# A change to a kernel

A Trainium2 kernel in raw Bass. Each change is traced through the code before it is run; then its result is given, and at the end why.

## The inputs

The reference program's inputs, by name, type and shape:

~~~text
x: float32 [2, 64, 1024]
ctx_4096: float32 [2, 1024, 1024]
L0_xattn_x1_scale: float32 [1]
L0_xattn_x1_zp: float32 [1]
L0_xattn_x2_scale: float32 [1]
L0_xattn_x2_zp: float32 [1]
L0_attn_wq: float32 [1024, 1024]
L0_attn_bq: float32 [1024]
L0_attn_wk: float32 [1024, 256]
L0_attn_bk: float32 [256]
L0_attn_wv: float32 [1024, 256]
L0_attn_bv: float32 [256]
L0_ffn_A: float32 [64, 16, 1024]
L0_ffn_B: float32 [64, 1024, 16]
L0_ffn_Wr: float32 [64, 1024]
L1_xattn_affine_w: float32 [16]
L1_xattn_affine_b: float32 [1]
L1_attn_Wq: float32 [1024, 1024]
L1_attn_Wk: float32 [1024, 256]
L1_attn_Wv: float32 [1024, 256]
L1_attn_Wo: float32 [1024, 1024]
L1_ffn_route_w: float32 [8, 1024]
L1_ffn_A: float32 [8, 16, 1024]
L1_ffn_Bw: float32 [8, 1024, 16]
~~~

## The kernel

This version passes the check below. Parts that the changes do not touch are left out, as marked.

~~~python
from contextlib import ExitStack
import numpy as np
import concourse.bass as bass
from concourse import mybir
F32 = mybir.dt.float32
BF16 = mybir.dt.bfloat16
U32 = mybir.dt.uint32
ALU = mybir.AluOpType
ACT = mybir.ActivationFunctionType
AX = mybir.AxisListType
P = 128
NB = 2
S = 64
D = 1024
KT = D // P
HALF = 512
H, KV, DH = 32, 8, 32
DKV = KV * DH
NPTS = 1024
NN = 16
TILES = NB * NPTS // P
PTP = 64
KROWS = 24
LO, HI = 128, 8
EXPERTS, RANK = 64, 16
EXP1 = 8
SCALING0 = 2.0
QMAX = 255.0
QMID = 128.0
MAGIC = 12582912.0
EPS = 1e-5
ATTN_SCALE = float(1.0 / np.sqrt(np.float32(DH)))
LOWEST = -3.0e38
U8 = mybir.dt.uint8
PAIRS = TILES // 2
GROUPS = ((0, 8), (8, 12), (12, 14), (14, 16))
LOW_BANK = (7, 7, 4, 5)
MASKED = -1.0e30
NORM_OF = (0, 1, 2, 4, 5)
C_ID, C_COS, C_SIN, C_MASK, C_IOTA, C_PCOL, C_SELJ, C_SELK = 0, 128, 160, 192, 256, 264, 265, 273
C_ALL = 289
def shape_constants():
# ... lines 43 to 48 left out
    c[:, C_COS:C_COS + DH] = np.tile(np.cos(ang), (1, 2))
# ... lines 50 to 59 left out
def build(nc, A, out):
    with ExitStack() as ctx:
        sems = {}
        def sem(name):
            if name not in sems:
                sems[name] = ctx.enter_context(nc.semaphore(name))
            return sems[name]
        def sb(name, shape, dt=F32):
            return ctx.enter_context(nc.sbuf_tensor(name, shape, dt))
# ... lines 69 to 73 left out
        xn = sb("xn", [P, D])
        xnT = sb("xnT", [P, D])
        bufX = sb("bufX", [P, 2048])
        bufY = sb("bufY", [P, 2048])
        bufZ = sb("bufZ", [P, 1280])
        vsb = sb("vsb", [P, NB, DKV])
# ... lines 80 to 89 left out
        smx = sb("smx", [P, H])
        sden = sb("sden", [P, H])
# ... lines 92 to 97 left out
        rt = sb("rt", [P, 6 * EXPERTS])
# ... lines 99 to 105 left out
        ident = cst[:, C_ID:C_ID + P]
        cosb = cst[:, C_COS:C_COS + DH]
        sinb = cst[:, C_SIN:C_SIN + DH]
        maskb = cst[:, C_MASK:C_MASK + S]
# ... lines 110 to 112 left out
        r1, r2, d1, d2, ss = (sc2[:, i:i + 1] for i in range(5))
        pair = [ctx.enter_context(nc.psum_tensor(n, [P, NPTS], F32)) for n in ("dist_ps", "pair1", "pair2", "pair3")]
        dist_ps = pair[0]
        bank = [pair[i // 2][:, (i % 2) * HALF:(i % 2 + 1) * HALF] for i in range(8)]
        c2 = arc[:, :].bitcast(BF16).rearrange("p (b k n) -> p b k n", b=NB, k=KT)
        BT = arc[:, :].rearrange("p (c n) -> p c n", c=KT)
        Wo = arc[:, :].rearrange("p (k n) -> p k n", k=KT)
        AT = ard[:, :].rearrange("p (k n) -> p k n", k=KT)
        Wq1 = ard[:, :].rearrange("p (k n) -> p k n", k=KT)
        W0 = are[:, :].rearrange("p (k n) -> p k n", k=KT)
        Wkv1 = are[:, 8192:12288].rearrange("p (k n) -> p k n", k=KT)
        LOb = [are[:, 0:8192].bitcast(BF16), ring[:, :].bitcast(BF16)]
        a1raw = are[:, 8192:9216]
        b1raw = are[:, 9216:10240].rearrange("p (k i r) -> p k i r", k=EXP1, i=8)
        rwraw = are[0:EXP1, 10240:11264]
        wrraw = ard[0:EXPERTS, 0:1024]
        slot = [ring[:, 2048 * i:2048 * i + 2048] for i in range(4)]
        bias = bufY[0:1, 0:1536]
        c1T = xnT[:, :].bitcast(BF16).rearrange("p (k b m) -> p k b m", k=KT, b=NB)
        xnTk = xnT[:, :].rearrange("p (k m) -> p k m", k=KT)
        qT = bufZ[:, 0:1024].rearrange("p (c m) -> p c m", c=8)
        kTt = bufZ[:, 1024:1280].rearrange("p (a m) -> p a m", a=2)
        PT = bufX[:, :].rearrange("p (r c m) -> p r c m", r=4, c=4)
        BT1 = knn_d[:, :]
        permuted = [(are if u < 4 else ring)[:, 1024 * (u % 4):1024 * (u % 4) + 1024] for u in range(8)] + [bperm[:, :]]
        knn_L = knn_rows[0:KROWS, 0:NPTS].bitcast(BF16).rearrange("r (b n) -> r b n", b=NB)
        knn_R = knn_rows[0:KROWS, NPTS:2 * NPTS].bitcast(BF16).rearrange("r (b n) -> r b n", b=NB)
        w = NB * NPTS // PTP
        pts = bufX[0:PTP, 0:3 * w].rearrange("p (q m) -> p q m", q=3)
        left = bufX[0:PTP, 3 * w:6 * w].rearrange("p (q m) -> p q m", q=3)
        ptp = bufX[0:PTP, 6 * w:11 * w].bitcast(BF16)[:, 0:9 * w].rearrange("p (t q m) -> p t q m", t=3, q=3)
        xyp = bufX[0:PTP, 11 * w:16 * w].bitcast(BF16).rearrange("p (t q m) -> p t q m", t=5, q=2)
        sqp = bufX[0:PTP, 16 * w:18 * w].bitcast(BF16)[:, 0:3 * w].rearrange("p (t m) -> p t m", t=3)
        w1T = knn_rows[:, 0:KT * (EXP1 + P)].rearrange("p (k n) -> p k n", k=KT)
        def layer_weights(l):
            if l == 0:
                return (lambda k, h: W0[:, k, h * HALF:(h + 1) * HALF], lambda k: W0[:, k, D:D + DKV],
                        lambda k: W0[:, k, D + DKV:D + 2 * DKV])
            return (lambda k, h: Wq1[:, k, h * HALF:(h + 1) * HALF], lambda k: Wkv1[:, k, 0:DKV],
                    lambda k: Wkv1[:, k, DKV:2 * DKV])
        ctx_v = A["ctx_4096"].rearrange("b (k p) n -> b p k n", p=P)
        out_v = out.rearrange("b s d -> (b s) d")
        xy_scratch = nc.dram_tensor("xy_scratch", (5, 2 * NB, NPTS), BF16, kind="Internal").ap()
        sq_scratch = nc.dram_tensor("sq_scratch", (3, NB, NPTS), BF16, kind="Internal").ap()
        lo_scratch = nc.dram_tensor("lo_scratch", (NB, P, P), BF16, kind="Internal").ap()
        block = ctx.enter_context(nc.Block())
        @block.sync
        def _(sp):
            def load(dst, src, name):
                sp.dma_start(dst, src).then_inc(sem(name), 16)
# ... lines 163 to 165 left out
            def load_ctx(i):
                if i >= 4:
                    sp.wait_ge(sem("c2_ready"), i - 3)
                b, kp = i // 4, i % 4
                load(slot[i % 4].rearrange("p (k n) -> p k n", k=2), ctx_v[b, :, 2 * kp:2 * kp + 2, :], f"ld_ctx{i}")
            load_ctx(0)
            sp.wait_ge(sem("parts_ready"), 3)
            sp.dma_start(xy_scratch.rearrange("t r (p i) -> p (t r) i", p=PTP),
                         xyp.rearrange("p t c (b i) -> p (t c b) i", b=NB)).then_inc(sem("parts_out"), 16)
            sp.dma_start(sq_scratch.rearrange("t r (p i) -> p (t r) i", p=PTP),
                         sqp.rearrange("p t (b i) -> p (t b) i", b=NB)).then_inc(sem("parts_out"), 16)
            load_ctx(1)
            sp.wait_ge(sem("knn_rows_set"), 2)
# ... lines 179 to 194 left out
            for i in range(4):
                sp.wait_ge(sem("prep_filled"), 4 * i + 4)
                load(slot[i].rearrange("p (k n) -> p k n", k=16),
                     A["L0_ffn_B"].rearrange("k (p i) r -> p k (i r)", i=8)[:, 16 * i:16 * i + 16, :], f"ld_b{i}")
            sp.wait_ge(sem("qkv_done"), 1)
            load(a1raw, A["L1_ffn_A"].rearrange("e r d -> (e r) d"), "ld_f1")
            load(b1raw.rearrange("p k i r -> p k (i r)"), A["L1_ffn_Bw"].rearrange("k (p i) r -> p k (i r)", i=8), "ld_f1")
            load(rwraw, A["L1_ffn_route_w"], "ld_f1")
            def low_rows(i):
                t0, t1 = GROUPS[i]
                b, r = t0 // 8, slice((t0 % 8) * NN, (t0 % 8) * NN + (t1 - t0) * NN)
                sp.wait_ge(sem("loT_ready"), i + 1)
                sp.dma_start(lo_scratch[b, r, :], loT[0:(t1 - t0) * NN, i, :]).then_inc(sem("flat_done"), 16)
                sp.wait_ge(sem("flat_done"), 16 * (i + 1))
                sp.wait_ge(sem("prep_filled"), 24 + 8 * b)
                for q in range(t0 // 2, t1 // 2):
                    c = q % 4
                    load(LOb[b][:, 4096 * c:4096 * c + 4096],
                         lo_scratch[b, 32 * c:32 * c + 32, :].rearrange("p n -> (p n)").partition_broadcast(P), f"row_done{q}")
# ... lines 214 to 228 left out
        def _(pe):
            mm, tp = nc.tensor.matmul, nc.tensor.transpose
            def dist(t):
                b, u, n4 = t // 8, (t // 4) % 2, t % 4
                if t == 0:
                    pe.wait_ge(sem("ld_knn"), 8 * 16)
                if t:
                    pe.wait_ge(sem("dist_free"), t)
                q = knn_L[:, b, :].rearrange("r (u i n) -> r u n i", u=2, n=4)[:, u, n4, :]
                for h in range(2):
                    m = mm(bank[h][:, :], q, knn_R[:, b, h * HALF:(h + 1) * HALF], start=True, stop=True)
                m.then_inc(sem("dist_ready"), 1)
            def transpose_x(n):
                for h in range(2):
                    pe.wait_ge(sem("xn_ready"), 2 * NORM_OF[n] + h + 1)
                    for k in range(4 * h, 4 * h + 4):
                        m = tp(bank[2 + h][:, (k % 4) * P:(k % 4 + 1) * P], xn[:, k * P:(k + 1) * P], ident)
                    m.then_inc(sem("xnT_filled"), 1)
# ... lines 247 to 261 left out
            def preps(first, n, banks, at=()):
                for i in range(n):
                    if i in at:
                        dist(at[i])
                    if i >= len(banks):
                        pe.wait_ge(sem("prep_evac"), first + i - len(banks) + 1)
                    prep(first + i, banks[i % len(banks)])
            def transpose_q(l):
                pe.wait_ge(sem("rope_done"), 3 * l + 2)
                for h in range(2):
                    for c in range(4):
                        m = tp(bank[2 + h][:, c * P:(c + 1) * P], bufX[:, (4 * h + c) * P:(4 * h + c + 1) * P], ident)
                    m.then_inc(sem("qT_filled"), 1)
            def transpose_k(l):
                pe.wait_ge(sem("rope_done"), 3 * l + 3)
                for a in range(2):
                    m = tp(bank[6][:, a * P:(a + 1) * P], bufX[:, D + a * P:D + (a + 1) * P], ident)
                m.then_inc(sem("kT_filled"), 1)
            def qkv(l, at):
                wq, wk, wv = layer_weights(l)
                groups = [(bank[4], lambda k: wq(k, 0), 0, HALF, "q_filled", "ld_wq"),
                          (bank[5], lambda k: wq(k, 1), HALF, HALF, "q_filled", "ld_wq"),
                          (bank[6][:, 0:DKV], wk, D, DKV, "k_filled", "ld_wk"),
                          (bank[7][:, 0:DKV], wv, D + DKV, DKV, "qkv_done", "ld_wv")]
                for g, (o, w, k0, n, filled, loaded) in enumerate(groups):
                    if l == 0:
                        mm(o, onesr[:, :], bias[:, k0:k0 + n], start=True, stop=False)
                    pe.wait_ge(sem(loaded), 16 * (l + 1))
                    for k in range(KT):
                        if (g, k) in at:
                            dist(at[g, k])
                        if l and (g, k) == (3, 0):
                            transpose_q(l)
                        if l and (g, k) == (3, 5):
                            transpose_k(l)
                        m = mm(o, xnTk[:, k, :], w(k), start=(l == 1 and k == 0), stop=(k == KT - 1))
                    m.then_inc(sem(filled), 1)
            def transpose_low(i):
                t0, t1 = GROUPS[i]
                pe.wait_ge(sem("lo_ready"), i + 1)
                tp(bank[LOW_BANK[i]][0:(t1 - t0) * NN, 0:P], lof[:, t0 * NN:t1 * NN], ident).then_inc(sem("loT_filled"), 1)
            def transpose_heads(n):
                pe.wait_ge(sem("heads_ready"), n + 1)
                for i in range(4):
                    c = 4 * (i // 2) + 2 * n + i % 2
                    m = tp(bank[6 + n][:, i * P:(i + 1) * P], xn[:, c * P:(c + 1) * P], ident)
                m.then_inc(sem("oT_filled"), 1)
            def attention(l, at, prep_a, prep_b):
                qkv(l, at)
                if prep_a:
                    pe.wait_ge(sem("ld_wr"), 16)
                    for k in range(KT):
                        m = tp(bank[4][:, k * EXPERTS:(k + 1) * EXPERTS], wrraw[:, k * P:(k + 1) * P],
                               ident[0:EXPERTS, 0:EXPERTS])
                    m.then_inc(sem("wrT_filled"), 1)
                    preps(*prep_a, {2: 7})
                    pe.wait_ge(sem("prep_evac"), prep_a[0] + prep_a[1])
                if l == 0:
                    transpose_q(l)
                    transpose_k(l)
                pe.wait_ge(sem("qkT_ready"), 3 * (l + 1))
                def scores(r):
                    for a in range(2):
                        for j in range(4):
                            for b in range(NB):
                                m = mm(bank[2 + r][S * b:S * b + S, (4 * a + j) * S:(4 * a + j + 1) * S],
                                       qT[32 * r:32 * r + 32, 4 * a + j, S * b:S * b + S],
                                       kTt[32 * r:32 * r + 32, a, S * b:S * b + S], start=True, stop=True)
                    m.then_inc(sem("scores_filled"), 1)
                def probs_transposed(r):
                    pe.wait_ge(sem("probs_ready"), 4 * l + r + 1)
                    for c in range(4):
                        m = tp(bank[2 + r][:, c * P:(c + 1) * P], bufY[:, r * HALF + c * P:r * HALF + (c + 1) * P], ident)
                    m.then_inc(sem("PT_filled"), 1)
                if l == 0:
                    dist(8)
                for r in range(3):
                    scores(r)
                if l == 0:
                    scores(3)
                    pe.wait_ge(sem("v_ready"), 4)
                    preps(*prep_b, {4: 9})
                    probs_transposed(0)
                    pe.wait_ge(sem("prep_evac"), prep_b[0] + prep_b[1])
                else:
                    probs_transposed(0)
                    scores(3)
                pe.wait_ge(sem("v_ready"), 4 * (l + 1))
                for r in range(4):
                    if r < 3:
                        probs_transposed(r + 1)
                    pe.wait_ge(sem("PT_ready"), 4 * l + r + 1)
                    for c in range(4):
                        g = 4 * (c // 2) + r
                        o = (2 * g + c % 2) * DH
                        for dup in range(2):
                            for b in range(NB):
                                m = mm(bank[(2 if r // 2 else 6) + dup][S * b:S * b + S, o:o + DH],
                                       PT[S * dup:S * dup + S, r, c, S * b:S * b + S],
                                       vsb[S * dup:S * dup + S, b, g * DH:(g + 1) * DH], start=True, stop=True)
                    if r % 2:
                        m.then_inc(sem("attn_filled"), 1)
                    if l and r == 2:
                        transpose_heads(0)
                    if l == 0 and r == 0:
                        dist(10)
            pe.wait_ge(sem("ld_cst"), 16)
            dist(0)
            transpose_x(0)
            pe.wait_ge(sem("xnT_ready"), 4)
            for i in range(8):
                b = i // 4
                if i == 2:
                    dist(1)
                pe.wait_ge(sem("c2_ready"), i + 1)
                for k in range(2 * (i % 4), 2 * (i % 4) + 2):
                    for h in range(2):
                        m = mm(bank[4 + 2 * b + h][:, :], c1T[:, k, b, :], c2[:, b, k, h * HALF:(h + 1) * HALF],
                               start=(k == 0), stop=(k == KT - 1))
                if i % 4 == 3:
                    m.then_inc(sem("xattn0_filled"), 1)
            dist(2)
# ... lines 384 to 447 left out
            for p in range(PAIRS):
                b = p // 4
                pe.wait_ge(sem("onehot_ready"), p + 1)
                if p >= 4:
                    pe.wait_ge(sem("picked"), p - 3)
                for g in (2 * p, 2 * p + 1):
                    for kk in range(NN):
                        blk = (g % 8) * NN + kk
                        for part in range(3):
                            m = mm(bank[g % 8][:, kk * 32:(kk + 1) * 32], LOb[b][:, blk * P:(blk + 1) * P],
                                   tpart[:, part, 32 * b:32 * b + 32], start=(part == 0), stop=(part == 2))
                m.then_inc(sem("gather_filled"), 1)
            R = bufY[:, 0:D].rearrange("p (u m j) -> p u j m", u=2, j=4)
            for u in range(2):
                pe.wait_ge(sem("picked"), PAIRS if u else PAIRS - 2)
                for j in range(4):
                    m = tp(bank[j // 2][:, (j % 2) * 256 + u * P:(j % 2) * 256 + (u + 1) * P], R[:, u, j, :], ident)
                    if u and j % 2:
                        m.then_inc(sem("mixed_filled"), 1)
            transpose_x(3)
            pe.wait_ge(sem("xnT_ready"), 10)
            attention(1, {}, None, None)
            transpose_heads(1)
            pe.wait_ge(sem("ld_wo"), 16)
            for h in range(2):
                for i, c in enumerate((0, 1, 4, 5, 2, 3, 6, 7)):
                    if h == 0 and i % 4 == 0:
                        pe.wait_ge(sem("oT_ready"), i // 4 + 1)
                    m = mm(bank[4 + h][:, :], xnTk[:, c, :], Wo[:, c, h * HALF:(h + 1) * HALF],
                           start=(i == 0), stop=(i == KT - 1))
                m.then_inc(sem("wo_filled"), 1)
            transpose_x(4)
            pe.wait_ge(sem("xnT_ready"), 12)
            for k in range(KT):
                m = mm(bank[6][:, 0:EXP1 + P], xnTk[:, k, :], w1T[:, k, :], start=(k == 0), stop=(k == KT - 1))
            m.then_inc(sem("h1_filled"), 1)
            pe.wait_ge(sem("wh_ready"), 1)
            tp(bank[7][:, 0:P], xn[:, 0:P], ident).then_inc(sem("whT_filled"), 1)
            pe.wait_ge(sem("whT_ready"), 1)
            for h in range(2):
                mm(bank[4 + h][:, :], xnTk[:, 0, :], BT1.rearrange("p (i q) -> p i q", i=8)[:, :, 64 * h:64 * h + 64],
                   start=True, stop=True).then_inc(sem("ffn1_filled"), 1)
        @block.scalar
        def _(act):
            cp = nc.scalar.copy
            def scale_ctx(i):
                act.wait_ge(sem(f"ld_ctx{i}"), 16)
                nc.scalar.activation(slot[i % 4], slot[i % 4], ACT.Relu, bias=z2, scale=r2)\
                    .then_inc(sem("ctx_scaled"), 1)
            def permute(u):
                if u < 8:
                    if u % 2 == 0:
                        act.wait_ge(sem(f"ld_b{u // 2}"), 16)
                    src = slot[u // 2][:, 1024 * (u % 2):1024 * (u % 2) + 1024].rearrange("p (k i r) -> p i k r", k=8, i=8)
                else:
                    src = b1raw.rearrange("p k i r -> p i k r")
                cp(permuted[u].rearrange("p (i k r) -> p i k r", i=8, k=8), src).then_inc(sem("perm_ready"), 1)
            def evac_preps(first, n, banks):
                for i in range(n):
                    g, bk = first + i, banks[i % len(banks)]
                    act.wait_ge(sem("prep_filled"), g + 1)
                    s, j = (g // 4) % 4, g % 4
                    if g < 16:
                        dst = AT[:, 2 * j:2 * j + 2, 256 * s:256 * s + 256]
                        src = bank[bk][:, :].rearrange("p (k n) -> p k n", k=2)
                    else:
                        dst = BT[:, 2 * s + j // 2, (j % 2) * HALF:(j % 2 + 1) * HALF]
                        src = bank[bk][:, :]
                    cp(dst, src).then_inc(sem("prep_evac"), 1)
            def attention(l, prep_a, prep_b):
                if prep_a:
                    act.wait_ge(sem("wrT_filled"), 1)
                    cp(wrT[:, :, :].rearrange("p k e -> p (k e)"), bank[4][:, :]).then_inc(sem("wrT_ready"), 1)
                    evac_preps(*prep_a)
                def evac_v():
                    act.wait_ge(sem("qkv_done"), l + 1)
                    for b in range(NB):
                        for dup in range(2):
                            cp(vsb[S * dup:S * dup + S, b, :], bank[7][S * b:S * b + S, 0:DKV]).then_inc(sem("v_ready"), 1)
                if l == 0:
                    evac_v()
                for h in range(2):
                    act.wait_ge(sem("qT_filled"), 2 * l + h + 1)
                    cp(bufZ[:, h * HALF:(h + 1) * HALF], bank[2 + h][:, :]).then_inc(sem("qkT_ready"), 1)
                act.wait_ge(sem("kT_filled"), l + 1)
                cp(bufZ[:, D:D + 2 * P], bank[6][:, 0:2 * P]).then_inc(sem("qkT_ready"), 1)
                if l:
                    evac_v()
                def exponentials(r):
                    act.wait_ge(sem("scores_shifted"), 4 * l + r + 1)
                    p = bufY[:, r * HALF:(r + 1) * HALF]
                    nc.scalar.activation(p, p, ACT.Exp, scale=ATTN_SCALE).then_inc(sem("probs_ready"), 1)
                def evac_probs(r):
                    act.wait_ge(sem("PT_filled"), 4 * l + r + 1)
                    cp(bufX[:, r * HALF:(r + 1) * HALF], bank[2 + r][:, :]).then_inc(sem("PT_ready"), 1)
                exponentials(0)
                exponentials(1)
                if l == 0:
                    exponentials(2)
                    evac_preps(*prep_b)
                    exponentials(3)
                    for r in range(4):
                        evac_probs(r)
                else:
                    for r in range(2):
                        evac_probs(r)
                        exponentials(2 + r)
                    evac_probs(2)
                    evac_probs(3)
            def load(dst, src, name):
                act.dma_start(dst, src).then_inc(sem(name), 16)
            load(x[:, :], A["x"].rearrange("b s d -> (b s) d"), "ld_x")
            for i, n in enumerate(("L0_xattn_x1_scale", "L0_xattn_x1_zp", "L0_xattn_x2_scale", "L0_xattn_x2_zp")):
# ... lines 561 to 564 left out
            for n, (o, w) in (("L0_attn_bq", (0, D)), ("L0_attn_bk", (D, DKV)), ("L0_attn_bv", (D + DKV, DKV))):
                load(bufY[0:1, o:o + w], A[n].unsqueeze(0), "ld_bias")
            act.wait_ge(sem("scal_ready"), 5)
            scale_ctx(0)
            scale_ctx(1)
            act.wait_ge(sem("c1T_ones"), 1)
            for h in range(2):
                act.wait_ge(sem("xnT_filled"), h + 1)
                for b in range(NB):
                    src = bank[2 + h][:, :].rearrange("p (k m) -> p k m", k=4)[:, :, S * b:S * b + S]
                    cp(c1T[:, 4 * h:4 * h + 4, b, S * b:S * b + S], src).then_inc(sem("xnT_ready"), 1)
            for i in range(2, 8):
                scale_ctx(i)
            for b in range(NB):
                act.wait_ge(sem("xattn0_filled"), b + 1)
                o, s = S * b, S * (1 - b)
                for h in range(2):
                    nc.scalar.activation(bufX[o:o + S, h * HALF:(h + 1) * HALF], bank[4 + 2 * b + h][s:s + S, :],
                                         ACT.Copy, scale=sc2[s:s + S, 2:3]).then_inc(sem("colsum_ready"), 1)
            act.wait_ge(sem("xattn0_filled"), 2)
            def evac_stage(n):
                for h in range(2):
                    act.wait_ge(sem("xnT_filled"), 2 * n + h + 1)
                    cp(xnT[:, h * HALF:(h + 1) * HALF], bank[2 + h][:, :]).then_inc(sem("xnT_ready"), 1)
            evac_stage(1)
            attention(0, (0, 8, (2, 3)), (8, 8, (6, 7)))
# ... lines 591 to 594 left out
            def evac_low(i):
                n = (GROUPS[i][1] - GROUPS[i][0]) * NN
                act.wait_ge(sem("loT_filled"), i + 1)
                cp(loT[0:n, i, :], bank[LOW_BANK[i]][0:n, 0:P]).then_inc(sem("loT_ready"), 1)
            evac_low(0)
            act.wait_ge(sem("route_top"), 1)
            nc.scalar.activation(rt[:, 256:320], rt[:, 0:64], ACT.Exp, bias=rstd[:, 2:3]).then_inc(sem("route_exp"), 1)
            for u in range(4, 8):
                permute(u)
            evac_low(1)
            evac_preps(24, 8, (2, 3))
            for h in range(2):
                act.wait_ge(sem("hgT_filled"), h + 1)
                cp(xnT[:, h * HALF:(h + 1) * HALF], bank[2 + h][:, :]).then_inc(sem("hgT_ready"), 1)
            act.wait_ge(sem("ld_f1"), 48)
            permute(8)
            evac_low(2)
            evac_low(3)
            act.wait_ge(sem("dist_ready"), TILES)
            for h in range(2):
                act.wait_ge(sem("f1_filled"), h + 1)
                cp(w1T[:, 4 * h:4 * h + 4, EXP1:EXP1 + P], bank[2 + h][:, :].rearrange("p (k n) -> p k n", k=4))\
                    .then_inc(sem("f1_evac"), 1)
            act.wait_ge(sem("tile_done"), TILES)
            for h in range(2):
                act.wait_ge(sem("f1_filled"), h + 3)
                cp(BT1[:, h * HALF:(h + 1) * HALF], bank[4 + h][:, :]).then_inc(sem("f1_evac"), 1)
            act.wait_ge(sem("f1_filled"), 5)
            cp(w1T[:, :, 0:EXP1], bank[7][:, 0:KT * EXP1].rearrange("p (k n) -> p k n", k=KT)).then_inc(sem("f1_evac"), 1)
            evac_stage(3)
            attention(1, None, None)
            for h in range(2):
                act.wait_ge(sem("oT_filled"), h + 1)
                cp(xnT[:, :].rearrange("p (a n m) -> p n a m", a=2, n=2)[:, h],
                   bank[6 + h][:, :].rearrange("p (a m) -> p a m", a=2)).then_inc(sem("oT_ready"), 1)
            evac_stage(4)
            act.wait_ge(sem("whT_filled"), 1)
            cp(xnTk[:, 0, :], bank[7][:, 0:P]).then_inc(sem("whT_ready"), 1)
        @block.vector
        def _(dve):
            v = nc.vector
            chain = [0]
            def link(ins):
                chain[0] += 1
                ins.then_inc(sem("dve_chain"), 1)
                dve.wait_ge(sem("dve_chain"), chain[0])
            def statistics(h, view=None):
                return v.bn_stats(stats[:, h, :], x[:, h * HALF:(h + 1) * HALF] if view is None else view)
            def normalise(n, meanwhile=None, parts=2):
                v.bn_aggr(mv[:, :], stats[:, 0:parts, :]).then_inc(sem("stats_ready"), 1)
                if meanwhile:
                    meanwhile()
                dve.wait_ge(sem("rstd_ready"), n + 1)
                for h in range(2):
                    c = slice(h * HALF, (h + 1) * HALF)
                    ins = v.tensor_scalar(xn[:, c], x[:, c], mv[:, 0:1], rstd[:, 0:1], ALU.subtract, ALU.mult)
                    if n:
                        ins.then_inc(sem("xn_ready"), 1)
                return ins
            def first_max(t):
                dve.wait_ge(sem("dist_ready"), t + 1)
                v.max(v8[:, 0, :], dist_ps[:, :]).then_inc(sem("max_done"), 1)
            def first_index(t):
                dve.wait_ge(sem("max_done"), 2 * t + 1)
                v.max_index(idx[:, t, 0:8], v8[:, 0, :], dist_ps[:, :])
            def take_out(t):
                if t:
                    dve.wait_ge(sem("tile_done"), t)
                v.match_replace(knn_d[:, :], v8[:, 0, :], dist_ps[:, :], LOWEST).then_inc(sem("dist_free"), 1)
            def second_max(t):
                dve.wait_ge(sem("dist_free"), t + 1)
                v.max(v8[:, 1, :], knn_d[:, :]).then_inc(sem("max_done"), 1)
            def second_index(t):
                dve.wait_ge(sem("max_done"), 2 * t + 2)
                v.max_index(idx[:, t, 8:16], v8[:, 1, :], knn_d[:, :]).then_inc(sem("tile_done"), 1)
            def advance(t):
                second_max(t)
                first_max(t + 1)
                second_index(t)
                first_index(t + 1)
                take_out(t + 1)
            def index_parts(i):
                t0, t1 = GROUPS[i]
                c = slice(t0 * NN, t1 * NN)
                ib = idx[:, t0:t1, :].rearrange("p t k -> p (t k)")
                dve.wait_ge(sem("tile_done"), t1)
                v.tensor_scalar(lo_part[:, c], ib, LO - 1, None, ALU.bitwise_and)
                link(v.tensor_scalar(hi_part[:, c], ib, 7, None, ALU.logical_shift_right))
                v.tensor_copy(lof[:, c], lo_part[:, c]).then_inc(sem("lo_ready"), 1)
                n = (t1 - t0) * NN
                v.tensor_tensor(hi_mask[:, c, :], hi_part[:, c].unsqueeze(2).to_broadcast([P, n, HI]),
                                iota8.unsqueeze(1).to_broadcast([P, n, HI]), ALU.is_equal).then_inc(sem("hi_mask_set"), 1)
            def onehot(q):
                b, c = q // 4, q % 4
                dve.wait_ge(sem(f"row_done{q}"), 16)
                a = LOb[b][:, 4096 * c:4096 * c + 4096]
                v.tensor_scalar(a, a, pcol, None, ALU.is_equal).then_inc(sem("onehot_ready"), 1)
            def round_ctx(i):
                dve.wait_ge(sem("ctx_scaled"), i + 1)
                v.tensor_scalar(slot[i % 4], slot[i % 4], QMAX, MAGIC, ALU.min, ALU.add).then_inc(sem("ctx_rounded"), 1)
            def rope(src, lo, g):
                hd, nr = DH // 2, src.shape[1] // (g * DH)
                ps = src.rearrange("p (r j d) -> p r j d", j=g, d=DH)
                flat, prod = bufX[:, lo:lo + nr * g * DH], bufZ[:, lo:lo + nr * g * DH]
                dst = flat.rearrange("p (j r d) -> p r j d", j=g, d=DH)
                a = prod.rearrange("p (j r d) -> p r j d", j=g, d=DH)
                def table(t, w):
                    return t.unsqueeze(1).unsqueeze(1).to_broadcast([P, nr, g, w])
                v.tensor_tensor(a, ps, table(cosb, DH), ALU.mult)
                v.tensor_tensor(dst[:, :, :, 0:hd], ps[:, :, :, hd:DH], table(sinb[:, 0:hd], hd), ALU.mult)
                link(v.tensor_tensor(dst[:, :, :, hd:DH], ps[:, :, :, 0:hd], table(sinb[:, hd:DH], hd), ALU.mult))
                v.tensor_tensor(flat, flat, prod, ALU.add).then_inc(sem("rope_done"), 1)
            def attention(l, mid, late):
                for h in range(2):
                    dve.wait_ge(sem("q_filled"), 2 * l + h + 1)
                    rope(bank[4 + h], h * HALF, 4)
                    for t in mid[h]:
                        advance(t)
                dve.wait_ge(sem("k_filled"), l + 1)
                rope(bank[6][:, 0:DKV], D, 1)
                for t in mid[2]:
                    advance(t)
                sdv = sden[:, :].rearrange("p (a r j) -> p r a j", a=2, r=4)
                for r in range(4):
                    dve.wait_ge(sem("scores_filled"), 4 * l + r + 1)
                    ps = bank[2 + r][:, :].rearrange("p (c m) -> p c m", c=8)
                    pd = bufY[:, r * HALF:(r + 1) * HALF].rearrange("p (c m) -> p c m", c=8)
# ... lines 722 to 726 left out
                    v.tensor_tensor(pd, ps, mx.unsqueeze(2).to_broadcast([P, 8, S]), ALU.subtract)\
                        .then_inc(sem("scores_shifted"), 1)
                    if l == 0:
                        if r == 0:
# ... lines 731 to 741 left out
                for r in range(4):
                    dve.wait_ge(sem("probs_ready"), 4 * l + r + 1)
                    ins = v.tensor_reduce(sdv[:, r], bufY[:, r * HALF:(r + 1) * HALF].rearrange("p (a j m) -> p a j m", a=2, j=4),
                                          AX.X, ALU.add)
# ... lines 746 to 749 left out
                for n in range(2):
                    dve.wait_ge(sem("attn_filled"), 2 * l + n + 1)
                    rd = smx[:, :].rearrange("p (a n g u) -> p n a g u", a=2, n=2, g=4)[:, n]
                    ov = xn[:, :].rearrange("p (a n g u d) -> p n a g u d", a=2, n=2, g=4, u=2)[:, n]
# ... lines 754 to 758 left out
                    if l:
                        ins.then_inc(sem("heads_ready"), 1)
                    else:
                        link(ins)
# ... lines 763 to 779 left out
            def quantiser():
                dve.wait_ge(sem("ld_scal"), 64)
                v.reciprocal(sc2[:, 0:1], s1).then_inc(sem("scal_ready"), 1)
                v.reciprocal(sc2[:, 1:2], s2).then_inc(sem("scal_ready"), 1)
                v.tensor_scalar(sc2[:, 2:3], z1, -1.0, QMID, ALU.mult, ALU.add).then_inc(sem("scal_ready"), 1)
                v.tensor_scalar(sc2[:, 3:4], z2, -1.0, QMID, ALU.mult, ALU.add).then_inc(sem("scal_ready"), 1)
                v.tensor_tensor(sc2[:, 4:5], s1, s2, ALU.mult).then_inc(sem("scal_ready"), 1)
                dve.wait_ge(sem("scal_ready"), 5)
            dve.wait_ge(sem("ld_x"), 16)
# ... lines 789 to 792 left out
            link(v.tensor_scalar(xn[:, :], xn[:, :], 0.0, QMAX, ALU.max, ALU.min))
            v.tensor_scalar(xn[:, :], xn[:, :], MAGIC, MAGIC + QMID, ALU.add, ALU.subtract).then_inc(sem("xn_ready"), 2)
            dve.wait_ge(sem("xn_ready"), 2)
            def sums():
                link(v.tensor_reduce(sc2[:, 5:6], xn[:, :], AX.X, ALU.add))
                link(v.scalar_tensor_tensor(out=sc2[:, 6:7], in0=d1, scalar=float(D), in1=sc2[:, 5:6], op0=ALU.mult, op1=ALU.add))
                link(v.tensor_tensor(sc2[:, 7:8], sc2[:, 6:7], d2, ALU.mult))
# ... lines 800 to 845 left out
            link(v.match_replace(s1_, v8[:, 2, :], s, LOWEST))
            v.tensor_scalar(rstd[:, 2:3], v8[:, 2, 0:1], -1.0, None, ALU.mult).then_inc(sem("route_top"), 1)
            link(v.max(v8[:, 3, :], s1_))
            link(v.match_replace(s2_, v8[:, 3, :], s1_, LOWEST))
# ... lines 850 to 893 left out
            R = bufY[:, 0:D].rearrange("p (u b n k j) -> p u b n k j", u=2, b=NB, n=4, k=NN)
            def pick(p):
                b, u, n4 = p // 4, (p // 2) % 2, 2 * (p % 2)
                to = R[:, u, b, n4:n4 + 2, :, :].rearrange("p n k j -> p (n k) j")
                got = pair[p % 4][:, :].rearrange("p (m h j) -> p m h j", h=HI, j=4)
                at = hi_mask[:, 2 * NN * p:2 * NN * (p + 1), :]
                dve.wait_ge(sem("gather_filled"), p + 1)
                for h in range(HI):
                    ins = v.copy_predicated(to, at[:, :, h:h + 1].to_broadcast([P, 2 * NN, 4]), got[:, :, h, :])
                    if h < HI - 1:
                        link(ins)
                ins.then_inc(sem("picked"), 1)
            dve.wait_ge(sem("hi_mask_set"), len(GROUPS))
            for p in range(PAIRS):
                pick(p)
                if p < 4:
                    onehot(4 + p)
            for h in range(2):
                dve.wait_ge(sem("mixed_filled"), h + 1)
                xs = x[:, h * HALF:(h + 1) * HALF]
                ins = v.scalar_tensor_tensor(out=xs, in0=bank[h][:, :], scalar=scal[:, 20:21], in1=xs, op0=ALU.add, op1=ALU.add)
                link(ins)
                ins = statistics(h)
            link(ins)
            normalise(4)
            attention(1, [[], [], []], [])
            for h in range(2):
                dve.wait_ge(sem("wo_filled"), h + 1)
                xs = x[:, h * HALF:(h + 1) * HALF]
                link(v.tensor_tensor(xs, bank[4 + h][:, :], xs, ALU.add))
                ins = statistics(h)
            link(ins)
            normalise(5)
            dve.wait_ge(sem("h1_filled"), 1)
            lg = rt[:, 0:8]
            link(v.tensor_copy(lg, bank[6][:, 0:EXP1]))
            link(v.max(v8[:, 2, :], lg))
            link(v.max_index(idx[:, 0, 0:8], v8[:, 2, :], lg))
            link(v.tensor_copy(rt[:, 8:9], idx[:, 0, 0:1]))
            link(v.tensor_scalar(rt[:, 16:24], iota8, rt[:, 8:9], v8[:, 2, 0:1], ALU.is_equal, ALU.mult))
            dve.wait_ge(sem("xnT_ready"), 12)
            v.tensor_tensor(xn[:, 0:P].rearrange("p (e r) -> p e r", r=RANK),
                            bank[6][:, EXP1:EXP1 + P].rearrange("p (e r) -> p e r", r=RANK),
                            rt[:, 16:24].unsqueeze(2).to_broadcast([P, EXP1, RANK]), ALU.mult).then_inc(sem("wh_ready"), 1)
            for h in range(2):
                dve.wait_ge(sem("ffn1_filled"), h + 1)
                xv, xo = (t[:, h * HALF:(h + 1) * HALF].rearrange("p (q i) -> p i q", i=8) for t in (x, xout))
                v.tensor_tensor(xo, bank[4 + h][:, :].rearrange("p (i q) -> p i q", i=8), xv, ALU.add)\
                    .then_inc(sem("out_ready"), 1)
        @block.gpsimd
        def _(pool):
# ... lines 945 to 950 left out
            def power(n):
                pool.wait_ge(sem("stats_ready"), n + 1)
                g.tensor_scalar(veps[:, :], mv[:, 1:2], EPS, None, ALU.add).then_inc(sem("veps_ready"), 1)
                pool.wait_ge(sem("veps_ready"), n + 1)
                g.tensor_tensor(rstd[:, 0:1], veps[:, :], rstd[:, 1:2], ALU.pow).then_inc(sem("rstd_ready"), 1)
            power(0)
            for i in range(8):
                pool.wait_ge(sem("ctx_rounded"), i + 1)
                b, kp = i // 4, i % 4
                g.tensor_scalar(c2[:, b, 2 * kp:2 * kp + 2, :].rearrange("p k n -> p (k n)"), slot[i % 4], 1.0,
                                -(MAGIC + QMID), ALU.mult, ALU.add).then_inc(sem("c2_ready"), 1)
            for n in range(1, 6):
                power(n)
_INS = ["x", "ctx_4096", "L0_xattn_x1_scale", "L0_xattn_x1_zp", "L0_xattn_x2_scale", "L0_xattn_x2_zp",
# ... lines 965 to 967 left out
def kernel(**inputs):
# ... lines 969 to 972 left out
    for name in _INS + ["consts"]:
        a = shape_constants() if name == "consts" else np.ascontiguousarray(inputs[name])
        arrays[f"in_{name}"] = a
        args[name] = nc.dram_tensor(f"in_{name}", a.shape, mybir.dt.from_np(a.dtype), kind="ExternalInput").ap()
    out = nc.dram_tensor("out", (NB, S, D), F32, kind="ExternalOutput").ap()
# ... lines 978 to 981 left out
~~~

## The check

Each version is built for the chip and then run in the instruction-level simulator with its race detector on. The run must end, and the outputs must be finite and agree with the reference within bounds. A version can fail by a data race, a semaphore race, a deadlock, NaN or inf, wrong values, a read of memory that it has not written, or a refusal by the build. The simulator fills memory that was never written with NaN and refuses most reads of bytes that still belong to an earlier tile.

## Change 1, to the kernel above

~~~diff
--- before.py
+++ after.py
@@ -133,6 +133,9 @@
         qT = bufZ[:, 0:1024].rearrange("p (c m) -> p c m", c=8)
         kTt = bufZ[:, 1024:1280].rearrange("p (a m) -> p a m", a=2)
         PT = bufX[:, :].rearrange("p (r c m) -> p r c m", r=4, c=4)
+        PT_AT = (0, 3, 1, 2)
+        def half_of(u):
+            return pair[u % 2][:, :].rearrange("p (r m) -> p r m", r=2)[:, :, 256 * (u // 2):256 * (u // 2) + 256]
         BT1 = knn_d[:, :]
         permuted = [(are if u < 4 else ring)[:, 1024 * (u % 4):1024 * (u % 4) + 1024] for u in range(8)] + [bperm[:, :]]
         knn_L = knn_rows[0:KROWS, 0:NPTS].bitcast(BF16).rearrange("r (b n) -> r b n", b=NB)
@@ -290,22 +293,104 @@
                     for k in range(KT):
                         if (g, k) in at:
                             dist(at[g, k])
-                        if l and (g, k) == (3, 0):
-                            transpose_q(l)
-                        if l and (g, k) == (3, 5):
-                            transpose_k(l)
                         m = mm(o, xnTk[:, k, :], w(k), start=(l == 1 and k == 0), stop=(k == KT - 1))
                     m.then_inc(sem(filled), 1)
             def transpose_low(i):
                 t0, t1 = GROUPS[i]
                 pe.wait_ge(sem("lo_ready"), i + 1)
                 tp(bank[LOW_BANK[i]][0:(t1 - t0) * NN, 0:P], lof[:, t0 * NN:t1 * NN], ident).then_inc(sem("loT_filled"), 1)
-            def transpose_heads(n):
-                pe.wait_ge(sem("heads_ready"), n + 1)
-                for i in range(4):
-                    c = 4 * (i // 2) + 2 * n + i % 2
-                    m = tp(bank[6 + n][:, i * P:(i + 1) * P], xn[:, c * P:(c + 1) * P], ident)
-                m.then_inc(sem("oT_filled"), 1)
+            def second_attention():
+                wq, wk, wv = layer_weights(1)
+                def project(o, w, ks, filled):
+                    for k in ks:
+                        m = mm(o, xnTk[:, k, :], w(k), start=(k == 0), stop=(k == KT - 1))
+                    if ks[-1] == KT - 1:
+                        m.then_inc(sem(filled), 1)
+                def queries_transposed(a):
+                    pe.wait_ge(sem("rope_done"), 5 + a)
+                    for c in range(4):
+                        m = tp(bank[4 + a][:, c * P:(c + 1) * P], bufX[:, (4 * a + c) * P:(4 * a + c + 1) * P], ident)
+                    m.then_inc(sem("qT_filled"), 1)
+                def scores(u):
+                    a, rp = u // 2, u % 2
+                    pe.wait_ge(sem("qkT_ready"), 5 + a)
+                    for r2 in range(2):
+                        r = 2 * rp + r2
+                        for j in range(4):
+                            for b in range(NB):
+                                m = mm(bank[r][S * b:S * b + S, (4 * a + j) * S:(4 * a + j + 1) * S],
+                                       qT[32 * r:32 * r + 32, 4 * a + j, S * b:S * b + S],
+                                       kTt[32 * r:32 * r + 32, a, S * b:S * b + S], start=True, stop=True)
+                    m.then_inc(sem("scores_filled"), 1)
+                def probs_transposed(u):
+                    pe.wait_ge(sem("probs_ready"), 4 + u + 1)
+                    for c in range(4):
+                        o = 256 * (u // 2) + c % 2 * P
+                        m = tp(bank[2 * (u % 2) + c // 2][:, o:o + P], bufY[:, u * HALF + c * P:u * HALF + (c + 1) * P], ident)
+                    m.then_inc(sem("PT_filled"), 1)
+                def values(u):
+                    a, rp = u // 2, u % 2
+                    pe.wait_ge(sem("v_ready"), 8)
+                    pe.wait_ge(sem("PT_ready"), 4 + u + 1)
+                    for c in range(4):
+                        r, jj = 2 * rp + c // 2, c % 2
+                        g = 4 * a + r
+                        for dup in range(2):
+                            o = 256 * a + (2 * r + jj) * DH
+                            for b in range(NB):
+                                m = mm(bank[6 + dup][S * b:S * b + S, o:o + DH],
+                                       PT[S * dup:S * dup + S, PT_AT[u], c, S * b:S * b + S],
+                                       vsb[S * dup:S * dup + S, b, g * DH:(g + 1) * DH], start=True, stop=True)
+                    if rp:
+                        m.then_inc(sem("attn_filled"), 1)
+                def heads_transposed(a):
+                    pe.wait_ge(sem("heads_ready"), a + 1)
+                    for c in range(4):
+                        m = tp(bank[0 if a else 4][:, c * P:(c + 1) * P], xn[:, (4 * a + c) * P:(4 * a + c + 1) * P], ident)
+                    m.then_inc(sem("oT_filled"), 1)
+                def out_projection(h, cs):
+                    for c in cs:
+                        m = mm(bank[4 + h][:, :], xnTk[:, c, :], Wo[:, c, h * HALF:(h + 1) * HALF], start=(c == 0), stop=(c == KT - 1))
+                    if cs[-1] == KT - 1:
+                        m.then_inc(sem("wo_filled"), 1)
+                every = range(KT)
+                pe.wait_ge(sem("ld_wk"), 32)
+                project(bank[6][:, 0:DKV], wk, every, "k_filled")
+                pe.wait_ge(sem("ld_wq"), 32)
+                project(bank[4], lambda k: wq(k, 0), every, "q_filled")
+                pe.wait_ge(sem("ld_wv"), 32)
+                project(bank[7][:, 0:DKV], wv, every, "qkv_done")
+                pe.wait_ge(sem("rope_done"), 4)
+                for a in range(2):
+                    m = tp(bank[6][:, 256 + a * P:256 + (a + 1) * P], bufX[:, D + a * P:D + (a + 1) * P], ident)
+                m.then_inc(sem("kT_filled"), 1)
+                queries_transposed(0)
+                project(bank[5], lambda k: wq(k, 1), range(0, 4), "q_filled")
+                pe.wait_ge(sem("qkT_ready"), 4)
+                scores(0)
+                scores(1)
+                project(bank[5], lambda k: wq(k, 1), range(4, KT), "q_filled")
+                probs_transposed(0)
+                probs_transposed(1)
+                queries_transposed(1)
+                values(0)
+                values(1)
+                scores(2)
+                heads_transposed(0)
+                scores(3)
+                pe.wait_ge(sem("ld_wo"), 16)
+                pe.wait_ge(sem("oT_ready"), 1)
+                out_projection(0, range(0, 4))
+                probs_transposed(2)
+                out_projection(1, range(0, 2))
+                probs_transposed(3)
+                out_projection(1, range(2, 4))
+                values(2)
+                values(3)
+                heads_transposed(1)
+                pe.wait_ge(sem("oT_ready"), 2)
+                for h in range(2):
+                    out_projection(h, range(4, KT))
             def attention(l, at, prep_a, prep_b):
                 qkv(l, at)
                 if prep_a:
@@ -361,8 +446,6 @@
                                        vsb[S * dup:S * dup + S, b, g * DH:(g + 1) * DH], start=True, stop=True)
                     if r % 2:
                         m.then_inc(sem("attn_filled"), 1)
-                    if l and r == 2:
-                        transpose_heads(0)
                     if l == 0 and r == 0:
                         dist(10)
             pe.wait_ge(sem("ld_cst"), 16)
@@ -466,16 +549,7 @@
                         m.then_inc(sem("mixed_filled"), 1)
             transpose_x(3)
             pe.wait_ge(sem("xnT_ready"), 10)
-            attention(1, {}, None, None)
-            transpose_heads(1)
-            pe.wait_ge(sem("ld_wo"), 16)
-            for h in range(2):
-                for i, c in enumerate((0, 1, 4, 5, 2, 3, 6, 7)):
-                    if h == 0 and i % 4 == 0:
-                        pe.wait_ge(sem("oT_ready"), i // 4 + 1)
-                    m = mm(bank[4 + h][:, :], xnTk[:, c, :], Wo[:, c, h * HALF:(h + 1) * HALF],
-                           start=(i == 0), stop=(i == KT - 1))
-                m.then_inc(sem("wo_filled"), 1)
+            second_attention()
             transpose_x(4)
             pe.wait_ge(sem("xnT_ready"), 12)
             for k in range(KT):
@@ -622,11 +696,38 @@
             act.wait_ge(sem("f1_filled"), 5)
             cp(w1T[:, :, 0:EXP1], bank[7][:, 0:KT * EXP1].rearrange("p (k n) -> p k n", k=KT)).then_inc(sem("f1_evac"), 1)
             evac_stage(3)
-            attention(1, None, None)
-            for h in range(2):
-                act.wait_ge(sem("oT_filled"), h + 1)
-                cp(xnT[:, :].rearrange("p (a n m) -> p n a m", a=2, n=2)[:, h],
-                   bank[6 + h][:, :].rearrange("p (a m) -> p a m", a=2)).then_inc(sem("oT_ready"), 1)
+            def queries(a):
+                act.wait_ge(sem("qT_filled"), 3 + a)
+                cp(bufZ[:, a * HALF:(a + 1) * HALF], bank[4 + a][:, :]).then_inc(sem("qkT_ready"), 1)
+            def exponentials(u):
+                act.wait_ge(sem("scores_shifted"), 4 + u + 1)
+                p = bufY[:, u * HALF:(u + 1) * HALF]
+                nc.scalar.activation(p, p, ACT.Exp, scale=ATTN_SCALE).then_inc(sem("probs_ready"), 1)
+            def evac_probs(u):
+                act.wait_ge(sem("PT_filled"), 4 + u + 1)
+                cp(bufX[:, PT_AT[u] * HALF:(PT_AT[u] + 1) * HALF].rearrange("p (r m) -> p r m", r=2),
+                   half_of(u)).then_inc(sem("PT_ready"), 1)
+            def evac_heads(a):
+                act.wait_ge(sem("oT_filled"), a + 1)
+                cp(xnT[:, a * HALF:(a + 1) * HALF], bank[0 if a else 4][:, :]).then_inc(sem("oT_ready"), 1)
+            act.wait_ge(sem("kT_filled"), 2)
+            cp(bufZ[:, D:D + 2 * P], bank[6][:, 256:512]).then_inc(sem("qkT_ready"), 1)
+            queries(0)
+            act.wait_ge(sem("qkv_done"), 2)
+            for b in range(NB):
+                for dup in range(2):
+                    cp(vsb[S * dup:S * dup + S, b, :], bank[7][S * b:S * b + S, 0:DKV]).then_inc(sem("v_ready"), 1)
+            exponentials(0)
+            exponentials(1)
+            evac_probs(0)
+            evac_probs(1)
+            queries(1)
+            evac_heads(0)
+            for u in (2, 3):
+                exponentials(u)
+            for u in (2, 3):
+                evac_probs(u)
+            evac_heads(1)
             evac_stage(4)
             act.wait_ge(sem("whT_filled"), 1)
             cp(xnTk[:, 0, :], bank[7][:, 0:P]).then_inc(sem("whT_ready"), 1)
@@ -916,7 +1017,39 @@
                 ins = statistics(h)
             link(ins)
             normalise(4)
-            attention(1, [[], [], []], [])
+            rden = smx[:, :].rearrange("p (a s u) -> p a u s", a=2, u=2)
+            def shift(u):
+                dve.wait_ge(sem("scores_filled"), 4 + u + 1)
+                pd = bufY[:, u * HALF:(u + 1) * HALF].rearrange("p (c m) -> p c m", c=8)
+                mx = rt[:, 8 * u:8 * u + 8]
+                link(v.tensor_tensor(pd.rearrange("p (r j) m -> p r j m", r=2), half_of(u).rearrange("p r (j m) -> p r j m", j=4),
+                                     maskb.unsqueeze(1).unsqueeze(1).to_broadcast([P, 2, 4, S]), ALU.add))
+                link(v.tensor_reduce(mx, pd, AX.X, ALU.max))
+                v.tensor_tensor(pd, pd, mx.unsqueeze(2).to_broadcast([P, 8, S]), ALU.subtract)\
+                    .then_inc(sem("scores_shifted"), 1)
+            def divide(a):
+                for u in (2 * a, 2 * a + 1):
+                    dve.wait_ge(sem("probs_ready"), 4 + u + 1)
+                    ins = v.tensor_reduce(sden[:, 8 * u:8 * u + 8], bufY[:, u * HALF:(u + 1) * HALF].rearrange("p (c m) -> p c m", c=8),
+                                          AX.X, ALU.add)
+                link(ins)
+                link(v.reciprocal(smx[:, 16 * a:16 * a + 16], sden[:, 16 * a:16 * a + 16]))
+                dve.wait_ge(sem("attn_filled"), 3 + a)
+                v.tensor_tensor(xn[:, a * HALF:(a + 1) * HALF].rearrange("p (s u d) -> p u s d", s=8, u=2),
+                                pair[3][:, :].rearrange("p (u a s d) -> p u a s d", u=2, a=2, s=8)[:, :, a],
+                                rden[:, a].unsqueeze(3).to_broadcast([P, 2, 8, DH]), ALU.mult).then_inc(sem("heads_ready"), 1)
+            dve.wait_ge(sem("k_filled"), 2)
+            rope(bank[6][:, 0:DKV], D, 1)
+            dve.wait_ge(sem("q_filled"), 3)
+            rope(bank[4], 0, 4)
+            shift(0)
+            shift(1)
+            dve.wait_ge(sem("q_filled"), 4)
+            rope(bank[5], HALF, 4)
+            divide(0)
+            shift(2)
+            shift(3)
+            divide(1)
             for h in range(2):
                 dve.wait_ge(sem("wo_filled"), h + 1)
                 xs = x[:, h * HALF:(h + 1) * HALF]
~~~

### Trace

1. The diff, hunk by hunk.
- Setup: `PT_AT = (0, 3, 1, 2)` and `half_of(u)`, a 256-column half of both banks of `pair[u % 2]`.
- PE: drops the l=1 transposes in `qkv` and `transpose_heads`. Adds `second_attention()` over banks 0-7, bufX, bufY, bufZ, xn, xnT, vsb, Wo, with k_filled, q_filled, qkv_done, kT/qT_filled, scores_filled, PT_filled, attn_filled, oT_filled, wo_filled.
- PE tail: the l=1 call and old Wo loop are replaced.
- ACT: new evacuations and exponentials on qkT_ready, v_ready, probs_ready, PT_ready, oT_ready.
- DVE: `shift`, `divide` and reordered `rope`, using rt[0:32], sden, smx, xn and pair[3].

2. Semaphore bases after layer 0: rope_done 3, q_filled 2, k_filled 1, qkv_done 1, qT_filled 2, kT_filled 1, qkT_ready 3, scores_filled 4, scores_shifted 4, probs_ready 4, PT_filled 4, PT_ready 4, v_ready 4, attn_filled 2, with heads_ready and oT_ready at 0. These match the old `4 * l + r + 1` style waits. New values are:
- K rope makes rope_done 4, Q halves 5 and 6; PE waits 4, then `5 + a`.
- qkT_ready becomes 4 (kT), 5, 6; `scores(u)` waits `5 + a`.
- attn_filled increments only when `rp` is 1, giving 3 and 4; `divide` waits `3 + a`.
- `project(bank[5], ..., range(0, 4))` ends at k=3 and increments nothing; the second call gives q_filled 4.

Each semaphore keeps one producing engine, so no wait can be met by a foreign increment.

3. Does the order close a cycle?
- PE does K, Q0 and V, waits rope_done 4 and 5, does half of Q1, then scores(0) and scores(1), which need qkT_ready 5.
- ACT supplies 4 and 5 before it waits for qkv_done 2, already issued by PE.
- DVE does rope K, rope Q0, shift(0), shift(1), then waits q_filled 4. PE reaches that increment right after scores(1), without waiting for a shift.
- probs_transposed(0) and (1) need exponentials, which ACT does next; ACT then evacuates on PT_filled 5 and 6.
- queries_transposed(1) needs rope_done 6, free of PE by then. ACT's queries(1) follows evac_probs(1). values(0) and (1) need PT_ready 5, 6.
- scores(2) needs qkT_ready 6. heads_transposed(0) needs divide(0), whose attn_filled 3 came from values(1).
- ACT's evac_heads(0) precedes exponentials(2), and PE issues its transpose before scores(3). shift(2), shift(3) follow divide(0). The last part runs probs 2, 3, then values, divide(1), heads 1.

No engine waits for something behind its own blocked instruction.

4. Banks 0-3. Scores u=0 write banks 0, 1 and u=1 banks 2, 3, columns 0:256; u=2, 3 use columns 256:512. Can scores(2) collide with ACT reading `half_of(0)`? It is issued after `values(1)`, whose `PT_ready` wait is 6, so both evacuations are complete. Can probs_transposed(0) meet a DVE read? probs_ready 5 follows scores_shifted 5, after the linked PSUM read. While probs_transposed(2) writes banks 0, 1, shift(3) reads banks 2, 3. Before probs_transposed(3) the wait is probs_ready 8. heads_transposed(1) overwrites bank 0 after PT_ready 7. Initially, banks 0, 1 were read by DVE before normalise(4), and banks 2, 3 by ACT before xnT_ready 10.

5. Banks 4-7.
- Bank 4: project, rope read (rope_done 5), transposed queries, ACT read (qkT_ready 5), heads transpose, ACT read (oT_ready 1), then Wo accumulation.
- Bank 5: rope read closes at rope_done 6, ACT's at qkT_ready 6, before out_projection(1).
- Bank 6: K transposes land in columns 256:512 after rope_done 4; ACT's read closes before values(0).
- Bank 7: `pe.wait_ge(sem("v_ready"), 8)` closes ACT's V reads.
- values(2) overwrites banks 6, 7 only after heads_ready 1, so divide(0) has finished.

DVE and the next bank user are thus ordered by completion.

6. Do the split accumulations survive? The Trainium skill's PSUM page says a first matmul clears written-bits over its whole bank in the quadrants touched. Between the two parts of bank 5's Q1, PE writes only banks 0-3. Between the parts of Wo in banks 4 and 5, writes go to banks 0-3, 6, 7 and 0. No foreign start reaches either bank. `start=(c == 0)` fires once per bank, stop at c=7. Scores and values have single-matmul groups, for which clearing bits leaves data intact.

7. Row tiles: that page also warns against different row tiles writing one bank together. Scores use row tile r only for bank r; values use the 64-row tile `dup` only for bank 6+dup. Full-height transposes into the same banks are separated from the preceding scores by waits. For scores(2) behind probs_transposed(0), PT_ready separates them.

8. bufX. Q0 at 0:512, Q1 at 512:1024, K at 1024:1280. PT blocks land at 0:512 (u=0), 1536:2048 (u=1), 512:1024 (u=2), 1024:1536 (u=3). Does evac_probs(1) destroy Q1 before it is transposed? Its destination is 1536:2048, precisely outside; rope Q1 may be writing 512:1024 meanwhile. evac_probs(2) follows PT_filled 7, after queries_transposed(1). K was transposed long before evac_probs(3). In bufZ, rope's products occupy the same half that ACT later overwrites, after the corresponding rope_done. scores(0) and (1) read only columns 0:512 and 1024:1152 while rope Q1 writes 512:1024.

9. xnT and xn. evac_heads(0) writes xnT[0:512]; all projections precede heads_transposed(0) on PE, so oT_filled 1 orders them. divide(0) writes xn[0:512] after transpose_x(3) was read. normalise(5) follows wo_filled 2. evac_stage(4) follows the final Wo reads through xnT_filled.

10. Layout. bufY chunk c of unit u holds r2=c//2 and j=2*(c%2)+dup. values puts it at bank 6+dup, column 256a+(2r+jj)*32, with g=4a+r. The output view `(s u d)` gives local head 2(2r+jj)+dup = 4r+j, the head of KV group g. sden column 8u+c is 16a+4r+j, and smx view `(a s u)` reads 16a+2s+u: the same number. For u=3, c=7: sden 31, head 31. Transposed heads chunk 4a+c meets Wo chunk 4a+c, so natural order holds.

11. Operands. The shift add reads [P,2,4,64] from PSUM, a broadcast SBUF mask, and writes bufY: one PSUM tensor input, same dimension count as rope. divide uses [P,2,8,32] with one PSUM input. GpSimd touches none of it. bufY 0:1024 was last read by the mixing transposes, awaited through mixed_filled 2. rt[0:32] is written before its read and reused later by DVE alone. The mask arithmetic of the old path (part of `attention`) and the contents in `shape_constants` are left out; MASKED = -1.0e30 fits an additive mask.

12. Same-engine dependencies in DVE: add, max and subtract are linked. divide's two reduces are followed by a link on the later one, in a strict FIFO engine, and the reciprocal is linked. The weight waits ld_wk, ld_wq, ld_wv at 32 and ld_wo at 16 equal the old values; the SP lines issuing them are left out, and no semaphore was removed.

13. Weighing: no fault was found. The riskiest access is evac_probs(1) beside rope Q1 in bufX, closed by `PT_AT[1]` = 3; next is the interleaved Wo accumulation, closed by bank separation. Residual risk lies in the mask's form and the unseen SP waits. The forecast is that the version should pass.

Verdict before the run: it passes the check (chance of passing: 87 in 100).

### Result

The version passed the check. It also gave the right result on a Trainium2 chip.

## Why change 1 passed

A near version failed with a data race:

~~~text
PsumBankConflict: PSUM bank conflict (core 0): PE WRITE(dist_ps) and the earlier PE WRITE(dist_ps) both use PSUM bank 0, partitions 0-31, and nothing orders them: the earlier instruction is PE instruction #1323 and engine PE is only synchronized with PE instructions through #1312. PSUM collision: two Tensor Engine matmuls from different row tiles (stationary operands at SBUF partitions 0 and 32, tiling mode 32x64) write the same PSUM bank quadrant (partitions 0-63 and 0-63) without ordering. The PE array runs different row tiles of one tiling mode concurrently; on trn2 this is NRT error 1004 (PSUM_COLLISION) at 4 or more fp32 columns per matmul and silently wrong sums at 1-2 columns.
[cut]
~~~

From that version to this one (the hunks that bear on the fault; 9 others are left out):

~~~diff
--- before.py
+++ after.py
@@ -317,5 +319,5 @@
                         for j in range(4):
                             for b in range(NB):
-                                m = mm(bank[u][S * b:S * b + S, (4 * r2 + j) * S:(4 * r2 + j + 1) * S],
+                                m = mm(bank[r][S * b:S * b + S, (4 * a + j) * S:(4 * a + j + 1) * S],
                                        qT[32 * r:32 * r + 32, 4 * a + j, S * b:S * b + S],
                                        kTt[32 * r:32 * r + 32, a, S * b:S * b + S], start=True, stop=True)
@@ -334,7 +337,7 @@
                         g = 4 * a + r
                         for dup in range(2):
-                            o = 256 * dup + (2 * r + jj) * DH
+                            o = 256 * a + (2 * r + jj) * DH
                             for b in range(NB):
-                                m = mm(bank[4 + a][S * b:S * b + S, o:o + DH],
+                                m = mm(bank[6 + dup][S * b:S * b + S, o:o + DH],
                                        PT[S * dup:S * dup + S, PT_AT[u], c, S * b:S * b + S],
                                        vsb[S * dup:S * dup + S, b, g * DH:(g + 1) * DH], start=True, stop=True)
~~~

The change could most easily have broken at row tiles sharing a PSUM bank. `scores(u)` handles two values of `r`, whose operands start at partitions `32 * r`, so they are different row tiles. Its target `bank[r]` gives each row tile its own bank: `scores(0)` uses banks 0 and 1, `scores(1)` banks 2 and 3. Units 2 and 3 return to those banks at columns 256:512 with the same row tile per bank. `values` likewise writes `bank[6 + dup]`, one bank for each 64-row tile `S * dup`.

The near version wrote `bank[u]`, so `r` = 0 and `r` = 1 both hit bank 0 in `scores(0)` with no wait between them. The message reports this: `dist_ps`, bank 0, stationary operands at partitions 0 and 32, mode 32x64. The ids do not name source lines, but those two matmul groups are the likely pair. Its `values` wrote both `dup` tiles to `bank[4 + a]`, the same fault by reading, though the shown message does not reach it.

The deciding rule, in both the message and the Trainium skill's PSUM page, is that different row tiles of one tiling mode must not write one bank quadrant without ordering. Issue order on PE is not enough.

The trace in hindsight. The forecast was right. Step 7 decided it: row tile `r` only for `bank[r]`, tile `dup` only for `bank[6 + dup]`.

Step 5 is false in "values(2) overwrites banks 6, 7": with `a` = 1 it writes columns 256:384, while `divide(0)` reads 0:256. They share banks, not bytes, and the ordering it cites holds.

Step 12 is loose in "add, max and subtract are linked": `shift` links the add and the max, while the subtract only increments `scores_shifted`. That is harmless, because DVE next reads that unit's `bufY` in `divide`, after a wait on `probs_ready`.

Step 13 ranks `evac_probs(1)` riskiest and leaves row tiles out, though the near version broke there.

Step 2's bases, step 11's mask and step 12's load waits rest partly on left-out lines. The pass settles those doubts for the simulator, and the stated correct chip result supports the mask form.

To carry over. When small-row matmuls are regrouped into shared PSUM banks, list for each bank the start partitions of the operands written to it, and require one row tile per bank quadrant, or a wait or an explicit drain between different ones of one tiling mode.
